# A change to a kernel

A Trainium2 kernel in raw Bass. Each change is traced through the code before it is run; then its result is given, and at the end why.

## The inputs

From the reference program:

~~~python
kernel_name = 'mk_prb_d2_jaxref_r8_1b3f9f'
~~~

The reference program's inputs, by name, type and shape:

~~~text
L0_attn_seq: float32 [4, 256, 256]
L0_attn_w_norm: float32 [256]
L0_attn_w_qkv: float32 [256, 6144]
L0_attn_w_out: float32 [2048, 256]
L0_attn_pm: float32 [2, 32, 16, 64]
L0_ffn_weight: float32 [256, 256]
L0_ffn_bias: float32 [256]
L0_ffn_ln_gamma: float32 [256]
L0_ffn_ln_beta: float32 [256]
L1_attn_w_qkv: float32 [2560, 256]
L1_attn_w_o: float32 [256, 2048]
L1_ffn_w_fc: float32 [1024, 256]
L1_ffn_w_proj: float32 [256, 1024]
~~~

## The kernel

This version passes the check below. Parts that the changes do not touch are left out, as marked.

~~~python
from contextlib import ExitStack
import numpy as np
import concourse.bass as bass
from concourse import mybir
F32 = mybir.dt.float32
F32R = mybir.dt.float32r
BF16 = mybir.dt.bfloat16
ALU = mybir.AluOpType
ACT = mybir.ActivationFunctionType
AX = mybir.AxisListType
P = 128
B, SEQ, DIM = 4, 256, 256
KC = DIM // P
H, DH = 32, 64
HKV = 4
HG = H // HKV
HC = H * DH // P
QKV1 = (H + 2 * HKV) * DH
FF = 4 * DIM
# ... lines 20 to 25 left out
RING = 6
ITS = B * HKV
UNITS = 6
N_UNITS = ITS * UNITS
# ... lines 30 to 46 left out
    return c
ORDER = ([("wq0T", j) for j in range(HC // 2)] + [("yT0", b) for b in range(B)]
# ... lines 49 to 55 stand in the diff
            "out0": "dve", "fcT": "act", "yT1": "dve"}
HI = {u: sum(w in ("qkvT", "yT1") for w, _ in ORDER[:n + 1]) for u, n in UNIT.items()}
def released(engine, n):
    return sum(RELEASES[what] == engine for what, _ in ORDER[:n + 1])
def build(nc, seq, w_qkv0, w_out0, pm, w_ffn0, bias0, w_qkv1, w_o1, w_fc, w_proj, vec, const, out):
    with ExitStack() as ctx:
        def sb(name, shape, dt=F32):
            return ctx.enter_context(nc.sbuf_tensor(name, shape, dt))
        def sem(name):
            return ctx.enter_context(nc.semaphore(name))
        bank = [ctx.enter_context(nc.psum_tensor(f"bank{i}", [P, 512], F32)) for i in range(8)]
# ... lines 67 to 81 left out
        winv = sb("winv", [P, 4])
        neg_magic = sb("neg_magic", [P, 1])
        table_use = sb("table_use", [P, 2])
# ... lines 85 to 89 left out
        def at(name, offset, shape, dt=F32):
            ends[0] = max(ends[0], offset + 4 * int(np.prod(shape[1:])))
            return nc.alloc_sbuf_tensor_at(name, shape, dt, offset=base + offset)
        K = 1024
        y0 = at("y0", 0, [P, B, 2, DIM])
        qkvT = [at(f"qkvT_{w}", 20 * K * i, [P, KC, QKV1], F32R) for i, w in enumerate(("hi", "lo"))]
# ... lines 96 to 98 left out
        woT = [at(f"woT_{w}", 72 * K + 16 * K * i, [P, HC, DIM], F32R) for i, w in enumerate(("hi", "lo"))]
# ... lines 100 to 103 left out
        wout0 = at("wout0", 88 * K, [P, HC, DIM])
        wq0 = at("wq0", 104 * K, [P, KC, H * DH])
# ... lines 106 to 127 stand in the diff
        ffn0T = at("ffn0T", 174 * K, [P, KC, DIM], F32R)
        pmn = at("pmn", 176 * K, [H, 2, 2, 2, DH])
# ... lines 130 to 135 left out
        ld = {n: sem("ld_" + n) for n in ("x", "cst", "vec", "bias", "pm", "ffn0", "wout", "qkv", "o", "fc", "proj", "rope")}
        ld_wq0 = [sem(f"ld_wq0_{i}") for i in range(WQ0_PIECES)]
        s_dve = sem("s_dve")
        filled = sem("filled")
        rel = {"act": sem("rel_act"), "dve": sem("rel_dve")}
# ... lines 141 to 143 left out
        const_done = sem("const_done")
        y0_done, y1_done = sem("y0_done"), sem("y1_done")
        sum_in, sum_out = sem("sum_in"), sem("sum_out")
        tern0, tern_fc, tern_proj = sem("tern0"), sem("tern_fc"), sem("tern_proj")
        lo0_done, y1_last = sem("lo0_done"), sem("y1_last")
        proj_full, proj_copied = sem("proj_full"), sem("proj_copied")
        zeroed, pm_full, blk_done = sem("zeroed"), sem("pm_full"), sem("blk_done")
        gT_done, g_T = sem("gT_done"), sem("g_T")
        g_mm, g_done, m_full, m_done = sem("g_mm"), sem("g_done"), sem("m_full"), sem("m_done")
# ... lines 153 to 159 stand in the diff
        raw_done, rope_done, split_done = sem("raw_done"), sem("rope_done"), sem("split_done")
        turn_landed = [sem(f"turn_landed{i}") for i in range(2)]
        placed = [sem(f"placed{i}") for i in range(2)]
        s_full, s_max, s_exp, t_full, t_hi, t_lo, pv_done = (sem(n) for n in
                                                             ("s_full", "s_max", "s_exp", "t_full", "t_hi", "t_lo", "pv_done"))
        v_hi, v_done, rs_done, s_norm, o_hi, o_done = sem("v_hi"), sem("v_done"), sem("rs_done"), sem("s_norm"), sem("o_hi"), sem("o_done")
# ... lines 166 to 189 stand in the diff
        def has_landed(engine, n):
            engine.wait_ge(placed[n % 2], 16 * sum(moves(m) for m in range(n % 2, n + 1, 2)))
        def rotated(n):
            return 2 * n + 1
        def filled_by(engine, f):
            b, n = PLACE[f]
            engine.wait_ge(full[b], n + 1)
            return bank[b]
# ... lines 198 to 203 stand in the diff
            c, h = ((1, 0), (1, 2), (0, 0), (0, 4), (1, 4), (1, 6))[u]
            return c, 2 if c else 4, h, P * (1 + c)
        def unit_columns(u):
            c, heads, h, _ = unit_heads(u)
            return slice(8 * c + h, 8 * c + h + heads)
        GROUPS = ((0, 1), (2,), (3,), (4, 5))
# ... lines 210 to 219 left out
            return [w[:, j:j + 2, P * c:P * c + P] for w in oT[it % 2]]
        def group_bank():
# ... lines 222 to 238 stand in the diff
        def norm1(engine, b):
            for t in (2 * b, 2 * b + 1):
# ... lines 241 to 244 left out
        def _(sp):
# ... lines 246 to 251 left out
            for i in range(WQ0_PIECES):
                sp.dma_start(wq0[:, :, piece * i:piece * i + piece],
                             wq0_cols[:, :, piece * i:piece * i + piece]).then_inc(ld_wq0[i], 16)
                if i == 0:
                    sp.dma_start(x[:, :, :, :], seq.rearrange("b (p e) d -> p b e d", e=2)).then_inc(ld["x"], 16)
            sp.dma_start(nat_ffn0[:, :, :], w_ffn0.rearrange("(c p) i -> p c i", p=P)).then_inc(ld["ffn0"], 16)
            sp.dma_start(nat_fc[:, :, :], w_fc.rearrange("(c p) n -> p c n", p=P)).then_inc(ld["fc"], 16)
            sp.dma_start(nat_proj[:, :, :], w_proj.rearrange("(c p) n -> p c n", p=P)).then_inc(ld["proj"], 16)
# ... lines 260 to 266 stand in the diff
                sp.wait_ge(raw_done, n + 1)
                if n >= 2:
                    sp.wait_ge(rope_done, rotated(n - 2))
                d = DH // 2
                for at_row in range(0, P, DH):
                    lower, upper = slice(at_row, at_row + d), slice(at_row + d, at_row + DH)
                    sp.dma_start(turned[lower, n % 2, :], raw[upper, n % 2, :]).then_inc(turn_landed[n % 2], 16)
                    sp.dma_start(turned[upper, n % 2, :], raw[lower, n % 2, :]).then_inc(turn_landed[n % 2], 16)
            def place_heads(n):
                what, *which = BLOCKS[n]
# ... lines 277 to 282 stand in the diff
                    b = which[0]
                    if b >= 2:
                        sp.wait_ge(s_full, (b - 1) * HKV * UNITS)
                for w in range(2):
                    for s in range(2):
                        src = split[s][DH * w:DH * w + DH, n % 2, :, :].bitcast(F32)
# ... lines 289 to 306 left out
        def _(act):
            act.dma_start(vecs[:, :, :], vec).then_inc(ld["vec"], 16)
            act.dma_start(m0[2 * H:2 * H + 1, :], bias0.rearrange("(a n) -> a n", a=1)).then_inc(ld["bias"], 16)
            def unit(what, j=0):
                n = UNIT[(what, j)]
                act.wait_ge(filled, n + 1)
                return bank[n % RING]
# ... lines 314 to 316 left out
            for w, blk in enumerate((blk_k, blk_v)):
                own = blk[:, :].rearrange("p (c n) -> p c n", n=68)
# ... lines 319 to 340 left out
            nc.scalar.activation(ffn0T[:, :, :], ps[:, :].rearrange("p (k n) -> p k n", k=KC),
                                 ACT.Identity, bias=neg_magic[:, 0:1]).then_inc(rel["act"], 1)
            def fc_T(j):
                ps = unit("fcT", j)
                nc.scalar.activation(fcT[:, :, 256 * j:256 * j + 256], ps[:, :].rearrange("p (k n) -> p k n", k=KC),
                                     ACT.Identity, bias=neg_magic[:, 0:1]).then_inc(rel["act"], 1)
            act.wait_ge(e_in, 1)
            nc.scalar.activation(small[:, 1, :], small[:, 0, :], ACT.Exp).then_inc(e_out, 1)
# ... lines 349 to 356 stand in the diff
                for k in range(KC):
                    ins = nc.scalar.activation(xT[0][:, k, SEQ * b:SEQ * b + SEQ].rearrange("p (t e) -> p t e", e=2),
                                               ps[:, k, :, :], ACT.Copy)
                ins.then_inc(hi_done, 1)
            for what, j in ORDER[UNIT[("fcT", 2)]:UNIT[("yT1", 2)]]:
                if what == "fcT":
                    fc_T(j)
                elif what == "probT0":
                    ps = unit("probT0")
                    nc.scalar.activation(probT0[0:2 * H, :], ps[0:2 * H, :], ACT.Copy).then_inc(rel["act"], 1)
                elif what == "qkvT":
# ... lines 368 to 382 stand in the diff
                    ins = nc.scalar.activation(ffn_h[t][:, 512 * half:512 * half + 512],
                                               bank[2 * (t % 2) + half][:, :], ACT.Gelu, scale=ffac[:, t, 0:1])
                ins.then_inc(f_gelu, 1)
            def hidden_hi(t, half):
                if 0 <= t < TILES:
                    act.wait_ge(f_T, 2 * t + half + 1)
                    nc.scalar.activation(hT[t % 2][0][:, 4 * half:4 * half + 4, :],
                                         hidden_bank(t, half)[:, :].rearrange("p (k n) -> p k n", k=4),
                                         ACT.Copy).then_inc(f_hi, 1)
            def hidden_y(t):
                act.wait_ge(f_norm, t + 1)
                nc.scalar.activation(ffn_h[t][:, :], ffn_h[t][:, :], ACT.Identity, bias=ffac[:, t, 4:5],
                                     scale=ffac[:, t, 3:4]).then_inc(f_y, 1)
            def proj_hi(j):
# ... lines 397 to 428 stand in the diff
                    act.wait_ge(t_full, n - 2)
                act.wait_ge(s_max, n + 1)
                _, heads, _, wide = unit_heads(u)
# ... lines 432 to 437 left out
            def probs_T(n):
                act.wait_ge(t_full, n + 1)
                if n >= 4:
                    act.wait_ge(pv_done, (n - 4) // UNITS * 4 + GROUP_OF[(n - 4) % UNITS] + 1)
                nc.scalar.activation(probT[0][:, n % 4, :], bank[2 + n % 2][:, :], ACT.Copy).then_inc(t_hi, 1)
# ... lines 443 to 451 stand in the diff
                    probs(n)
# ... lines 453 to 468 stand in the diff
            def root(a, n):
                pool.wait_ge(root_in, n)
                pool.tensor_tensor(a, a, neg_half[:, 0:a.shape[1], 0:a.shape[2]], ALU.pow).then_inc(root_out, 1)
            def own(ins, n):
                ins.then_inc(rope_done, 1)
                pool.wait_ge(rope_done, n)
# ... lines 475 to 484 left out
            def rope_products(n):
                at = C_KC if BLOCKS[n][0] == "k" else C_QC
                cos, sin = (cst[:, a:a + SEQ].rearrange("p (j t) -> p j t", j=1).to_broadcast([P, 2, SEQ]) for a in (at, at + SEQ))
                whole, half, a, z = (t[:, n % 2, :].rearrange("p (j t) -> p j t", j=2) for t in (raw, turned, rope_a, rope_b))
                pool.wait_ge(raw_done, n + 1)
                pool.tensor_tensor(a, whole, cos, ALU.mult)
                pool.wait_ge(turn_landed[n % 2], 64 * (n // 2 + 1))
                own_done(pool.tensor_tensor(z, half, sin, ALU.mult))
            def rope_sums(n):
                if n >= 2:
                    has_landed(pool, n - 2)
                a, z = (t[:, n % 2, :].rearrange("p (j t) -> p j t", j=2) for t in (rope_a, rope_b))
                hi, lo = (t[:, n % 2, :, :] for t in split)
                pool.tensor_tensor(hi, a, z, ALU.add)
                own_done(pool.tensor_tensor(a, a, z, ALU.add))
# ... lines 500 to 513 stand in the diff
        def _(dve):
            count = [0]
# ... lines 516 to 521 left out
            def unit(what, j=0):
                n = UNIT[(what, j)]
                dve.wait_ge(filled, n + 1)
                return bank[n % RING]
# ... lines 526 to 560 left out
            def ternary(w, inverse):
                link(dve.tensor_scalar(w, w, inverse, 1.0, ALU.mult, ALU.min))
                return dve.tensor_scalar(w, w, -1.0, MAGIC, ALU.max, ALU.add)
# ... lines 564 to 605 left out
            dve.tensor_reduce(wsum[:, 2:3], nat_proj[:, :, :], AX.XY, ALU.add, apply_absolute_value=True).then_inc(sum_in, 1)
            dve.wait_ge(m_full, 1)
            dve.tensor_copy(m0[0:2 * H, :], bank[6][0:2 * H, 0:DIM]).then_inc(m_done, 1)
            dve.wait_ge(sum_out, 2)
            link(dve.tensor_scalar(wscale[:, 2:3], bank[7][:, 2:3], 1.0 / (DIM * FF), None, ALU.mult))
            link(dve.tensor_scalar(winv[:, 2:3], wscale[:, 2:3], EPS_BIT, None, ALU.add))
# ... lines 612 to 618 stand in the diff
            def y1_lo(b):
                ps = unit("yT1", b)[:, :].rearrange("p (k e t) -> p k t e", k=KC, e=2)
                dve.wait_ge(hi_done, HI[("yT1", b)])
                for k in range(KC):
                    at = slice(SEQ * b, SEQ * b + SEQ)
                    ins = dve.tensor_tensor(xT[1][:, k, at].rearrange("p (t e) -> p t e", e=2), ps[:, k, :, :],
                                            xT[0][:, k, at].bitcast(F32).rearrange("p (t e) -> p t e", e=2), ALU.subtract)
                ins.then_inc(rel["dve"], 1)
            for j in range(2):
                qkv_lo(j)
            for what, b in ORDER[UNIT[("out0", 0)]:UNIT[("yT1", 2)]]:
# ... lines 630 to 633 left out
                else:
# ... lines 635 to 639 left out
                    own = slice(2 * b, 2 * b + 2)
# ... lines 641 to 652 left out
            def hidden_stats(t):
                dve.wait_ge(f_gelu, t + 1)
                dve.bn_stats(fstat[:, t, 0:6], ffn_h[t][:, 0:512])
                link(dve.bn_stats(fstat[:, t, 6:12], ffn_h[t][:, 512:1024]))
                link(dve.bn_aggr(fmv[:, t, :], fstat[:, t, :]))
                fm, fv = fmv[:, t, 0:1], fmv[:, t, 1:2]
                ask(ffac[:, t, 1:2], fv, EPS_BIT)
                link(dve.reciprocal(ffac[:, t, 2:3], fv))
                link(dve.tensor_tensor(ffac[:, t, 2:3], ffac[:, t, 2:3], fv, ALU.mult))
            def hidden_factors(t):
                dve.wait_ge(root_out, t + B + 3)
                link(dve.tensor_scalar(ffac[:, t, 3:4], ffac[:, t, 1:2], ffac[:, t, 2:3], wscale[:, 2:3], ALU.mult, ALU.mult))
                dve.tensor_scalar(ffac[:, t, 4:5], ffac[:, t, 3:4], fmv[:, t, 0:1], -1.0, ALU.mult, ALU.mult).then_inc(f_norm, 1)
            def hidden_lo(t, half):
                dve.wait_ge(f_hi, 2 * t + half + 1)
                dve.tensor_tensor(hT[t % 2][1][:, 4 * half:4 * half + 4, :], hidden_bank(t, half)[:, :].rearrange("p (k n) -> p k n", k=4),
                                  hT[t % 2][0][:, 4 * half:4 * half + 4, :].bitcast(F32), ALU.subtract).then_inc(f_lo, 1)
            def ffn_add(t):
                dve.wait_ge(f_out, t + 1)
# ... lines 672 to 713 stand in the diff
                dve.tensor_reduce(neg_max[n // UNITS % 2][:, unit_columns(n % UNITS)],
                                  bank[n % 2][:, :].rearrange("p (h k) -> p h k", h=heads),
                                  AX.X, ALU.max, negate=True).then_inc(s_max, 1)
            def normalise(n):
                dve.wait_ge(s_exp, n + 1)
                _, heads, _, wide = unit_heads(n % UNITS)
                own = unit_columns(n % UNITS)
                par = n // UNITS % 2
# ... lines 722 to 726 left out
            def probs_lo(n):
                dve.wait_ge(t_hi, n + 1)
                hi, lo = (w[:, n % 4, :] for w in probT)
                dve.tensor_tensor(lo, bank[2 + n % 2][:, :], hi.bitcast(F32), ALU.subtract).then_inc(t_lo, 1)
            def heads_lo(it, i):
                dve.wait_ge(o_hi, it * 4 + i + 1)
                hi, lo = group_place(it, i)
                dve.tensor_tensor(lo, group_bank(), hi.bitcast(F32), ALU.subtract).then_inc(o_done, 1)
            def add_out(b):
# ... lines 736 to 742 stand in the diff
                    normalise(n - 1)
                if 2 <= n < N_UNITS + 2:
                    probs_lo(n - 2)
# ... lines 746 to 754 stand in the diff
            def ring(what, j=0):
                n = UNIT[(what, j)]
                if n >= RING:
                    engine = RELEASES[ORDER[n - RING][0]]
                    pe.wait_ge(rel[engine], released(engine, n - RING))
                return bank[n % RING]
            def transposes(ps, blocks):
                for j, a in enumerate(blocks):
                    ins = pe.transpose(ps[:, P * j:P * j + P], a, ident)
                return ins
# ... lines 765 to 808 left out
            ins.then_inc(filled, 1)
            pe.wait_ge(ld["wout"], 16)
            for c in range(HC):
                ins = pe.matmul(bank[6][0:2 * H, 0:DIM], blk_v[:, 64 * c:64 * c + 64], wout0[:, c, :],
                                start=c == 0, stop=c == HC - 1)
# ... lines 814 to 820 stand in the diff
                transposes(ps, [nat_fc[:, c, P * k:P * k + P] for k in range(KC) for c in (2 * j, 2 * j + 1)]).then_inc(filled, 1)
            pe.wait_ge(ld["qkv"], 16)
            qkv_T(0)
            pe.wait_ge(sum_in, 2)
            pe.matmul(bank[7][:, 2:3], ones, wsum[:, 2:3], start=True, stop=True).then_inc(sum_out, 1)
# ... lines 826 to 848 left out
            def y1_T(b):
                ps = ring("yT1", b)
                if b < B - 1:
                    pe.wait_ge(y1_done, b + 1)
                else:
                    pe.wait_ge(y1_last, 1)
                transposes(ps, [y1[:, b, e, P * k:P * k + P] for k in range(KC) for e in range(2)]).then_inc(filled, 1)
# ... lines 856 to 862 left out
            def fc(t):
                if t >= 2:
                    pe.wait_ge(f_gelu, t - 1)
                col = SEQ * (t // 2) + t % 2
                for half in range(2):
                    n = 0
                    for k in range(KC):
                        for s in range(2):
                            ins = pe.matmul(bank[2 * (t % 2) + half][:, :], xT[s][:, k, col:col + 2 * P - 1:2],
                                            fcT[:, k, 512 * half:512 * half + 512], start=n == 0, stop=n == 3)
                            n += 1
                ins.then_inc(f_fc, 1)
            def hidden_T(t, half):
                pe.wait_ge(f_y, t + 1)
                if t == ALONE and half == 1:
                    pe.wait_ge(f_gelu, TILES)
                elif t > ALONE:
                    pe.wait_ge(f_lo, 2 * t + half - 1)
                elif t or half:
                    pe.wait_ge(f_lo, 2 * t + half)
                transposes(hidden_bank(t, half), [ffn_h[t][:, P * k:P * k + P] for k in range(4 * half, 4 * half + 4)]).then_inc(f_T, 1)
            def proj(t):
                pe.wait_ge(f_lo, 2 * t + 2)
                if t >= 1:
                    pe.wait_ge(f_add, t)
                n = 0
                for k in range(FF // P):
                    for s in range(2):
                        ins = pe.matmul(bank[5][:, 0:DIM], hT[t % 2][s][:, k, :], projT[:, k, :],
# ... lines 892 to 907 stand in the diff
                if at >= 2:
                    emptied(pe, FILL[at - 2])
# ... lines 910 to 915 stand in the diff
                        for k in range(KC):
                            at = cols + P * j
                            ins = pe.matmul(bank[place][:, SEQ * j:SEQ * j + SEQ], qkvT[w][:, k, at:at + P],
                                            xT[s][:, k, SEQ * b:SEQ * b + SEQ], start=i == 0, stop=i == 5)
                            i += 1
# ... lines 921 to 926 stand in the diff
                    for s, w in W:
                        for k in range(KC):
                            at = SEQ * b + P * c
                            ins = pe.matmul(bank[place][:, 256 * c:256 * c + 256], xT[s][:, k, at:at + P],
# ... lines 931 to 939 stand in the diff
                        project_heads(f, f[1], H * DH)
                    else:
                        project_values(f, f[1])
            pe.wait_ge(rel["act"], released("act", len(ORDER) - 1))
            pe.wait_ge(rel["dve"], released("dve", UNIT[("yT1", 0)]))
            def proj_T(j):
                if j == 0:
                    pe.wait_ge(tern_proj, 1)
                if j < 2:
                    pe.wait_ge(rel["dve"], released("dve", len(ORDER) - 1))
                else:
# ... lines 951 to 986 stand in the diff
                if u == 0 or u == 3:
                    has_landed(pe, BLOCK["q", it, u // 3])
                if u == 0 and g == 0:
                    has_landed(pe, BLOCK["k", b])
# ... lines 991 to 997 stand in the diff
                    for s in range(2):
                        pe.matmul(ps[:, keys * j:keys * j + keys], qT[it % 2][:, h + j, P * c:P * c + P], kT[b % 2][:, g, s, 0:keys],
# ... lines 1000 to 1002 left out
                          skip_group_check=True).then_inc(s_full, 1)
            def prob_T(n):
# ... lines 1005 to 1010 stand in the diff
                units = [it * UNITS + u for u in GROUPS[i]]
                pe.wait_ge(t_lo, units[-1] + 1)
# ... lines 1013 to 1030 left out
            def project_out(it, half):
# ... lines 1032 to 1038 left out
                for e in range(2):
                    for s, w in W:
                        for j in (2 * half, 2 * half + 1):
                            first = g == 0 and half == 0 and e == 0 and (s, w) == (0, 0) and j == 0
                            final = g == HKV - 1 and half == 1 and e == 1 and (s, w) == (0, 1) and j == 3
                            ins = pe.matmul(bank[BANK_OUT][:, DIM * e:DIM * e + DIM], oT[it % 2][s][:, j, e:e + 2 * P - 1:2],
# ... lines 1045 to 1052 stand in the diff
                if 2 <= n < N_UNITS + 2:
                    prob_T(n - 2)
                if group_at(n):
                    heads_out(*group_at(n))
                if n < N_UNITS:
# ... lines 1058 to 1063 stand in the diff
_VECS = ["L0_ffn_ln_gamma", "L0_ffn_ln_beta", "L0_attn_w_norm"]
def kernel(**inputs):
# ... lines 1066 to 1081 left out
~~~

## The check

Each version is built for the chip and then run in the instruction-level simulator with its race detector on. The run must end, and the outputs must be finite and agree with the reference within bounds. A version can fail by a data race, a semaphore race, a deadlock, NaN or inf, wrong values, a read of memory that it has not written, or a refusal by the build. The simulator fills memory that was never written with NaN and refuses most reads of bytes that still belong to an earlier tile. The race detector takes semaphore waits and drains, with what follows from them, as order. Queue order serves between TensorE's matmuls and transposes, except in the row-tile case below; on another engine it does not order a compute instruction's write after an earlier compute instruction's read, whatever the distance. It also counts as data races, when nothing orders them, two engines on one PSUM bank and 32-partition quadrant, reads included; two matmuls from different row tiles of one tiling mode into one bank and quadrant; and two Pool instructions in which different Q7 cores both read or both write the same 16 partitions, the cores being counted from each operand's start partition. A wait on an engine's compute instruction covers its earlier compute instructions. Most reads of SBUF or PSUM bytes last written under another tensor's name are refused, padding included.

## Change 1, to the kernel above

~~~diff
--- before.py
+++ after.py
@@ -49,7 +49,7 @@
          + [("ffn0T", 0), ("score0", 0)] + [("fcT", j) for j in range(FF // 256)]
          + [("qkvT", 0), ("probT0", 0), ("qkvT", 1)]
          + [("out0", 0), ("out0", 1), ("qkvT", 2), ("out0", 2), ("yT1", 0), ("out0", 3), ("yT1", 1), ("yT1", 2), ("yT1", 3)])
-RING_QKV = 3
+RING_QKV = (8, 0, 1)
 assert len(ORDER) % RING == 0
 UNIT = {key: n for n, key in enumerate(ORDER)}
 RELEASES = {"yT0": "act", "ffn0T": "act", "wq0T": "act", "score0": "dve", "qkvT": "dve", "probT0": "act",
@@ -106,22 +106,22 @@
         y1 = at("y1", 104 * K, [P, B, 2, DIM])
         ffn_h = [at(f"ffn_h{t}", k * K, [P, FF]) for t, k in enumerate((104, 112, 108, 116, 128, 132, 112, 116))]
         oT = [[at(f"oT{i}_{w}", k * K + 4 * K * j, [P, 4, SEQ], F32R) for j, w in enumerate(("hi", "lo"))]
-              for i, k in enumerate((112, 64))]
+              for i, k in enumerate((148, 64))]
         nat_qkv = at("nat_qkv", 120 * K, [P, QKV1 // P, DIM])
         qT = [at(f"qT{i}", 120 * K + 8 * K * i, [P, HG, SEQ], F32R) for i in range(2)]
         raw = at("raw", 136 * K, [P, 2, 512])
         hT = [[at(f"hT{i}_{w}", 140 * K + 8 * K * i + 4 * K * j, [P, FF // P, P], F32R) for j, w in enumerate(("hi", "lo"))]
               for i in range(2)]
-        prob = [at(f"prob{i}", 140 * K + 2 * K * i, [P, 512]) for i in range(3)]
-        probT = [at(f"probT_{w}", k * K, [P, 4, 512], F32R) for w, k in (("hi", 104), ("lo", 146))]
+        prob = [at(f"prob{i}", 56 * K + 2 * K * i, [P, 512]) for i in range(3)]
+        probT = [at(f"probT_{w}", k * K, [P, 4, 512], F32R) for w, k in (("hi", 104), ("lo", 112))]
         yT_full = at("yT_full", 156 * K, [P, B, 512])
         split = [at(f"split_{w}", 156 * K + 4 * K * i, [P, 2, 2, SEQ], F32R) for i, w in enumerate(("hi", "lo"))]
         nat_proj = at("nat_proj", 164 * K, [P, 2, FF])
         rope_a = at("rope_a", 164 * K, [P, 2, 512])
         rope_b = at("rope_b", 168 * K, [P, 2, 512])
         nat_fc = at("nat_fc", 180 * K, [P, FF // P, DIM])
-        nat_o = at("nat_o", 172 * K, [P, 2, H * DH])
-        kT = [at(f"kT{i}", k * K, [P, HKV, 2, SEQ], F32R) for i, k in enumerate((172, 56))]
+        nat_o = at("nat_o", 188 * K, [P, 2, H * DH])
+        kT = [at(f"kT{i}", k * K, [P, HKV, 2, SEQ], F32R) for i, k in enumerate((172, 140))]
         turned = at("turned", 180 * K, [P, 2, 512])
         v = [at(f"v{i}", 188 * K + 4 * DH * 33 * i, [P, 33 * DH], F32R) for i in range(2)]
         nat_ffn0 = at("nat_ffn0", 172 * K, [P, 2, DIM])
@@ -153,7 +153,7 @@
         e_in, e_out, prob0 = sem("e_in"), sem("e_out"), sem("prob0")
         f_fac, f_fc, f_gelu, f_norm, f_y, f_T, f_hi, f_lo, f_out, f_add = (
             sem("f_" + n) for n in ("fac", "fc", "gelu", "norm", "y", "T", "hi", "lo", "out", "add"))
-        sh_full, sh_hi, sh_done = sem("sh_full"), sem("sh_hi"), sem("sh_done")
+        sh_hi, sh_done = sem("sh_hi"), sem("sh_done")
         full = {6: sem("full6"), 7: sem("full7")}
         out_full, out_added = sem("out_full"), sem("out_added")
         v_zero = sem("v_zero")
@@ -166,24 +166,30 @@
         stored = sem("stored")
         block = ctx.enter_context(nc.Block())
         BANK_O, BANK_OUT = 4, 5
+        TILES = 8
+        ALONE = 5
+        STEPS = TILES + 4
         def of_batch(it):
             return it // HKV, it % HKV
         def fills_at(it, u):
             b, g = of_batch(it)
             if u == 5 and it + 2 < ITS:
-                return [("q", it + 2, 0)]
+                return [("q", it + 2, 0)] + ([("k", b + 1)] if g == 1 and b + 1 < B else [])
             if u == 0 and it + 1 < ITS:
                 return [("q", it + 1, 1)]
-            if u == 4 and g == 1 and b + 1 < B:
-                return [("k", b + 1)]
             if u == 4 and g == 2 and b + 1 < B:
                 return [("v", b + 1)]
             return []
-        PREPARE_STEPS = {5: [("k", 0)], 6: [("q", 0, 0)], 8: [("v", 0)], 9: [("q", 0, 1)], 11: [("q", 1, 0)]}
-        FILL = ([f for step in sorted(PREPARE_STEPS) for f in PREPARE_STEPS[step]]
+        SPARE_EARLY = {2: [("qkvT", 5)], 3: [("woT", 0)], 4: [("woT", 3)], 5: [("woT", 6), ("woT", 7)]}
+        SPARE_LATE = {0: [("qkvT", 9), ("qkvT", 2)], 1: [("qkvT", 3), ("qkvT", 4)], 2: [("qkvT", 6), ("qkvT", 7), ("k", 0)],
+                      3: [("woT", 1), ("woT", 2)], 4: [("woT", 4), ("woT", 5), ("q", 0, 0)], 5: [("q", 0, 1)], 6: [("v", 0)],
+                      7: [("q", 1, 0)]}
+        SLOTS_AT = {8: (0,), 9: (1,), 10: (2,), 11: (3,)}
+        FILL = ([f for step in range(TILES) for part in (SPARE_EARLY, SPARE_LATE) for f in part.get(step, ())]
                 + [f for it in range(ITS) for u in range(UNITS) for f in fills_at(it, u)])
+        SHADE = {f: n for n, f in enumerate(f for f in FILL if f[0] in ("qkvT", "woT"))}
         PLACE = {f: (6 + n % 2, n // 2) for n, f in enumerate(FILL)}
-        BLOCKS = [f for f in FILL if f[0] != "v"]
+        BLOCKS = [f for f in FILL if f[0] in ("q", "k")]
         BLOCK = {f: n for n, f in enumerate(BLOCKS)}
         def moves(n):
             return 8 if BLOCKS[n][0] == "k" else 4
@@ -198,6 +204,8 @@
         def emptied(engine, f):
             if f[0] == "v":
                 engine.wait_ge(v_done, f[1] + 1)
+            elif f in SHADE:
+                engine.wait_ge(sh_done, SHADE[f] + 1)
             else:
                 engine.wait_ge(raw_done, BLOCK[f] + 1)
         def unit_heads(u):
@@ -222,17 +230,11 @@
             return bank[BANK_O][:, 0:2 * P].rearrange("p (j q) -> p j q", q=P)
         def v_blocks(par):
             return v[par][:, 0:32 * DH].rearrange("p (g c w z d) -> p g c w z d", g=HKV, c=2, w=2, z=2)
-        TILES = 8
-        ALONE = 5
-        STEPS = TILES + 4
-        SHADE = [("qkvT", j) for j in range(RING_QKV, QKV1 // 256)] + [("woT", j) for j in range(HC // 2)]
-        SHADE_EARLY = {2: (4,), 3: (7,), 4: (10,), 5: (13, 14)}
-        SHADE_LATE = {0: (0, 1), 1: (2, 3), 2: (5, 6), 3: (8, 9), 4: (11, 12)}
         def hidden_bank(t, half):
-            return bank[2 if half and t >= ALONE else 4]
-        def shade_places(n):
-            what, j = SHADE[n]
-            src = bank[6 + n % 2][:, :].rearrange("p (k n) -> p k n", k=2)
+            return bank[3 if half and t >= ALONE else 4]
+        def shade_places(f):
+            what, j = f
+            src = bank[PLACE[f][0]][:, :].rearrange("p (k n) -> p k n", k=2)
             if what == "qkvT":
                 return [w[:, :, 256 * j:256 * j + 256] for w in qkvT], src
             return [w[:, 2 * j:2 * j + 2, :] for w in woT], src
@@ -260,7 +262,6 @@
             sp.dma_start(wout0[:, :, :], w_out0.rearrange("(c p) n -> p c n", p=P)).then_inc(ld["wout"], 16)
             sp.dma_start(nat_qkv[:, :, :], w_qkv1.rearrange("(c p) n -> p c n", p=P)).then_inc(ld["qkv"], 16)
             sp.dma_start(cst[:, C_QC:C_ALL], const[:, C_QC:C_ALL]).then_inc(ld["rope"], 16)
-            sp.wait_ge(filled, UNIT[("out0", B - 1)] + 1)
             sp.dma_start(nat_o[:, :, :], w_o1.rearrange("(c p) n -> p c n", p=P)).then_inc(ld["o"], 16)
             rows = out.rearrange("b (p e) d -> p b e d", e=2)
             def turn_halves(n):
@@ -277,6 +278,8 @@
                 sp.wait_ge(split_done, n + 1)
                 if what == "q":
                     it, half = which
+                    if n < 2:
+                        sp.wait_ge(sh_done, len(SHADE))
                     if it >= 2:
                         sp.wait_ge(s_full, (it - 2) * UNITS + 3 * half + 3)
                 else:
@@ -349,8 +352,8 @@
             fc_T(0)
             fc_T(1)
             def qkv_hi(j):
-                ps = unit("qkvT", j)
-                nc.scalar.activation(qkvT[0][:, :, 256 * j:256 * j + 256], ps[:, :].rearrange("p (k n) -> p k n", k=KC),
+                ps, at = unit("qkvT", j), 256 * RING_QKV[j]
+                nc.scalar.activation(qkvT[0][:, :, at:at + 256], ps[:, :].rearrange("p (k n) -> p k n", k=KC),
                                      ACT.Copy).then_inc(hi_done, 1)
             def y1_hi(b):
                 ps = unit("yT1", b)[:, :].rearrange("p (k e t) -> p k t e", k=KC, e=2)
@@ -368,15 +371,18 @@
                     qkv_hi(j)
                 elif what == "yT1":
                     y1_hi(j)
-            def copies(fills):
+            def empty(fills):
                 for f in fills:
-                    if f[0] == "v":
-                        continue
-                    n = BLOCK[f]
-                    ps = filled_by(act, f)
-                    if n >= 2:
-                        act.wait_ge(rope_done, rotated(n - 2))
-                    nc.scalar.activation(raw[:, n % 2, :], ps[:, :], ACT.Copy).then_inc(raw_done, 1)
+                    if f in SHADE:
+                        filled_by(act, f)
+                        (hi, _), src = shade_places(f)
+                        nc.scalar.activation(hi, src, ACT.Copy).then_inc(sh_hi, 1)
+                    elif f[0] != "v":
+                        n = BLOCK[f]
+                        ps = filled_by(act, f)
+                        if n >= 2:
+                            act.wait_ge(rope_done, rotated(n - 2))
+                        nc.scalar.activation(raw[:, n % 2, :], ps[:, :], ACT.Copy).then_inc(raw_done, 1)
             def gelu(t):
                 act.wait_ge(f_fc, t + 1)
                 for half in range(2):
@@ -397,32 +403,6 @@
                 act.wait_ge(proj_full, j + 1)
                 nc.scalar.activation(projT[:, 2 * j:2 * j + 2, :], bank[4 + j % 2][:, :].rearrange("p (k n) -> p k n", k=2),
                                      ACT.Identity, bias=neg_magic[:, 0:1]).then_inc(proj_copied, 1)
-            def shade_hi(units):
-                for n in units:
-                    act.wait_ge(sh_full, n + 1)
-                    (hi, _), src = shade_places(n)
-                    nc.scalar.activation(hi, src, ACT.Copy).then_inc(sh_hi, 1)
-            nc.scalar.activation(table_use[:, 0:1], neg_magic[:, :], ACT.Gelu)
-            act.wait_ge(f_fac, 1)
-            for step in range(STEPS):
-                hidden_hi(step - 3, 0)
-                if 0 <= step - 2 < TILES:
-                    hidden_y(step - 2)
-                copies(PREPARE_STEPS.get(step - 1, ()))
-                shade_hi(SHADE_EARLY.get(step, ()))
-                if step == 2:
-                    proj_hi(0)
-                    proj_hi(1)
-                hidden_hi(step - 3, 1)
-                if step < TILES:
-                    gelu(step)
-                if step == 1:
-                    y1_hi(2)
-                    y1_hi(3)
-                if step == 2:
-                    proj_hi(2)
-                    proj_hi(3)
-                shade_hi(SHADE_LATE.get(step, ()))
             def probs(n):
                 it, u = n // UNITS, n % UNITS
                 if n >= 3:
@@ -443,9 +423,7 @@
             def heads_hi(it, i):
                 act.wait_ge(pv_done, it * 4 + i + 1)
                 nc.scalar.activation(group_place(it, i)[0], group_bank(), ACT.Copy).then_inc(o_hi, 1)
-            copies(PREPARE_STEPS.get(STEPS - 1, ()))
-            nc.scalar.activation(table_use[:, 1:2], neg_magic[:, :], ACT.Exp)
-            for n in range(N_UNITS + 3):
+            def slot(n):
                 if 2 <= n < N_UNITS + 2:
                     probs_T(n - 2)
                 if n < N_UNITS:
@@ -453,16 +431,39 @@
                 if group_at(n):
                     heads_hi(*group_at(n))
                 if n < N_UNITS:
-                    copies(fills_at(n // UNITS, n % UNITS))
+                    empty(fills_at(n // UNITS, n % UNITS))
+            nc.scalar.activation(table_use[:, 0:1], neg_magic[:, :], ACT.Gelu)
+            act.wait_ge(f_fac, 1)
+            for step in range(STEPS):
+                hidden_hi(step - 3, 0)
+                if 0 <= step - 2 < TILES:
+                    hidden_y(step - 2)
+                empty(SPARE_EARLY.get(step, ()))
+                if step == 2:
+                    proj_hi(0)
+                    proj_hi(1)
+                hidden_hi(step - 3, 1)
+                if step < TILES:
+                    gelu(step)
+                if step == TILES - 1:
+                    nc.scalar.activation(table_use[:, 1:2], neg_magic[:, :], ACT.Exp)
+                if step == 1:
+                    y1_hi(2)
+                    y1_hi(3)
+                if step == 2:
+                    proj_hi(2)
+                    proj_hi(3)
+                empty(SPARE_LATE.get(step, ()))
+                for n in SLOTS_AT.get(step, ()):
+                    slot(n)
+            for n in range(sum(map(len, SLOTS_AT.values())), N_UNITS + 3):
+                slot(n)
         @block.gpsimd
         def _(pool):
             pool.memset(blk_k[:, :], 0.0).then_inc(zeroed, 1)
             pool.memset(blk_v[:, :], 0.0).then_inc(zeroed, 1)
             pool.wait_ge(zeroed, 2)
             pool.memset(probT0[2 * H:2 * H + 1, :], 1.0).then_inc(zeroed, 1)
-            pool.wait_ge(zeroed, 3)
-            for par in range(2):
-                pool.memset(v[par][:, :].bitcast(F32), 0.0).then_inc(v_zero, 1)
             pool.wait_ge(zeroed, 3)
             pool.memset(neg_half[:, :, :], -0.5).then_inc(zeroed, 1)
             pool.wait_ge(zeroed, 4)
@@ -500,14 +501,27 @@
                 pool.tensor_tensor(lo, a, hi.bitcast(F32), ALU.subtract).then_inc(split_done, 1)
             def tile_root(t):
                 root(ffac[:, t:t + 1, 1:2], t + B + 3)
-            for t in range(TILES - 2):
+            def zero_values(par):
+                pool.wait_ge(sh_done, len(SHADE))
+                own = v[par][:, :].rearrange("p (n d) -> p n d", d=DH)[:, 0:33:2, :]
+                pool.memset(own.bitcast(F32), 0.0).then_inc(v_zero, 1)
+            for t in range(3):
                 tile_root(t)
             pool.wait_ge(ld["rope"], 16)
             rope_products(0)
-            tile_root(TILES - 2)
+            tile_root(3)
             rope_sums(0)
-            tile_root(TILES - 1)
-            for n in range(1, len(BLOCKS)):
+            tile_root(4)
+            rope_products(1)
+            tile_root(5)
+            zero_values(0)
+            rope_sums(1)
+            tile_root(6)
+            rope_products(2)
+            tile_root(7)
+            rope_sums(2)
+            zero_values(1)
+            for n in range(3, len(BLOCKS)):
                 rope_products(n)
                 rope_sums(n)
         @block.vector
@@ -612,7 +626,7 @@
             link(dve.reciprocal(winv[:, 2:3], winv[:, 2:3]))
             def qkv_lo(j):
                 ps = unit("qkvT", j)
-                at = slice(256 * j, 256 * j + 256)
+                at = slice(256 * RING_QKV[j], 256 * RING_QKV[j] + 256)
                 dve.wait_ge(hi_done, HI[("qkvT", j)])
                 dve.tensor_tensor(qkvT[1][:, :, at], ps[:, :].rearrange("p (k n) -> p k n", k=KC),
                                   qkvT[0][:, :, at].bitcast(F32), ALU.subtract).then_inc(rel["dve"], 1)
@@ -672,42 +686,21 @@
                 dve.tensor_tensor(x[:, t // 2, t % 2, :], x[:, t // 2, t % 2, :], bank[5][:, 0:DIM],
                                   ALU.add).then_inc(f_add, 1)
             def values(b):
-                if b == 0:
-                    dve.wait_ge(v_zero, 2)
+                if b < 2:
+                    dve.wait_ge(v_zero, b + 1)
                 val = filled_by(dve, ("v", b))[:, :].rearrange("p (c g d) -> p c g d", c=2, g=HKV)
                 hi, lo = (v_blocks(b % 2)[:, :, :, w, 1, :].rearrange("p g c d -> p c g d") for w in range(2))
                 dve.tensor_copy(hi, val).then_inc(v_hi, 1)
                 dve.wait_ge(v_hi, b + 1)
                 dve.tensor_tensor(lo, val, hi.bitcast(F32), ALU.subtract).then_inc(v_done, 1)
-            def new_values(fills):
-                for what, *which in fills:
-                    if what == "v":
-                        values(*which)
-            def shade_lo(units):
-                for n in units:
-                    dve.wait_ge(sh_hi, n + 1)
-                    (hi, lo), src = shade_places(n)
-                    dve.tensor_tensor(lo, src, hi.bitcast(F32), ALU.subtract).then_inc(sh_done, 1)
-            for step in range(STEPS):
-                t = step - 3
-                if 0 <= t < TILES:
-                    hidden_lo(t, 0)
-                if 1 <= step <= TILES:
-                    hidden_stats(step - 1)
-                if step == 0:
-                    ternary(nat_proj[:, :, :], winv[:, 2:3]).then_inc(tern_proj, 1)
-                if step == 1:
-                    y1_lo(2)
-                    y1_lo(3)
-                shade_lo(SHADE_EARLY.get(step, ()))
-                new_values(PREPARE_STEPS.get(step - 1, ()))
-                if 0 <= t < TILES:
-                    hidden_lo(t, 1)
-                if 1 <= step <= TILES:
-                    hidden_factors(step - 1)
-                if t >= 1:
-                    ffn_add(t - 1)
-                shade_lo(SHADE_LATE.get(step, ()))
+            def empty(fills):
+                for f in fills:
+                    if f in SHADE:
+                        dve.wait_ge(sh_hi, SHADE[f] + 1)
+                        (hi, lo), src = shade_places(f)
+                        dve.tensor_tensor(lo, src, hi.bitcast(F32), ALU.subtract).then_inc(sh_done, 1)
+                    elif f[0] == "v":
+                        values(f[1])
             def maxima(n):
                 dve.wait_ge(s_full, n + 1)
                 _, heads, _, _ = unit_heads(n % UNITS)
@@ -736,7 +729,7 @@
                 dve.wait_ge(out_full, b + 1)
                 dst = x[:, b, :, :]
                 dve.tensor_tensor(dst, dst, bank[BANK_OUT][:, :].rearrange("p (e n) -> p e n", e=2), ALU.add).then_inc(out_added, 1)
-            for n in range(N_UNITS + 3):
+            def slot(n):
                 if n < N_UNITS:
                     maxima(n)
                 if 1 <= n < N_UNITS + 1:
@@ -746,9 +739,32 @@
                 if group_at(n):
                     heads_lo(*group_at(n))
                 if n < N_UNITS:
-                    new_values(fills_at(n // UNITS, n % UNITS))
+                    empty(fills_at(n // UNITS, n % UNITS))
                 if n % (HKV * UNITS) == UNITS - 1 and n >= HKV * UNITS:
                     add_out(n // (HKV * UNITS) - 1)
+            for step in range(STEPS):
+                t = step - 3
+                if 0 <= t < TILES:
+                    hidden_lo(t, 0)
+                if 1 <= step <= TILES:
+                    hidden_stats(step - 1)
+                if step == 0:
+                    ternary(nat_proj[:, :, :], winv[:, 2:3]).then_inc(tern_proj, 1)
+                if step == 1:
+                    y1_lo(2)
+                    y1_lo(3)
+                empty(SPARE_EARLY.get(step, ()))
+                if 0 <= t < TILES:
+                    hidden_lo(t, 1)
+                if 1 <= step <= TILES:
+                    hidden_factors(step - 1)
+                if t >= 1:
+                    ffn_add(t - 1)
+                empty(SPARE_LATE.get(step, ()))
+                for n in SLOTS_AT.get(step, ()):
+                    slot(n)
+            for n in range(sum(map(len, SLOTS_AT.values())), N_UNITS + 3):
+                slot(n)
             add_out(B - 1)
         @block.tensor
         def _(pe):
@@ -814,7 +830,8 @@
             ins.then_inc(m_full, 1)
             def qkv_T(j):
                 ps = ring("qkvT", j)
-                transposes(ps, [nat_qkv[:, c, P * k:P * k + P] for k in range(KC) for c in (2 * j, 2 * j + 1)]).then_inc(filled, 1)
+                transposes(ps, [nat_qkv[:, c, P * k:P * k + P] for k in range(KC)
+                                 for c in (2 * RING_QKV[j], 2 * RING_QKV[j] + 1)]).then_inc(filled, 1)
             for j in range(FF // 256):
                 ps = ring("fcT", j)
                 pe.wait_ge(tern_fc, 1)
@@ -892,16 +909,6 @@
                                         start=n == 0, stop=n == 2 * FF // P - 1)
                         n += 1
                 ins.then_inc(f_out, 1)
-            def shade_T(n):
-                if n >= 2:
-                    pe.wait_ge(sh_done, n - 1)
-                what, j = SHADE[n]
-                if what == "qkvT":
-                    blocks = [nat_qkv[:, c, P * k:P * k + P] for k in range(KC) for c in (2 * j, 2 * j + 1)]
-                else:
-                    pe.wait_ge(ld["o"], 16)
-                    blocks = [nat_o[:, k, P * c:P * c + P] for c in (2 * j, 2 * j + 1) for k in range(2)]
-                transposes(bank[6 + n % 2], blocks).then_inc(sh_full, 1)
             W = [(0, 0), (1, 0), (0, 1)]
             def next_place(f):
                 at = FILL.index(f)
@@ -910,6 +917,8 @@
                 return PLACE[f][0]
             def project_heads(f, b, cols):
                 place = next_place(f)
+                if f == ("q", 1, 0):
+                    pe.wait_ge(sh_done, len(SHADE))
                 for j in range(2):
                     i = 0
                     for s, w in W:
@@ -921,6 +930,8 @@
                 ins.then_inc(full[place], 1)
             def project_values(f, b):
                 place = next_place(f)
+                if b == 0:
+                    pe.wait_ge(sh_done, len(SHADE))
                 cols = (H + HKV) * DH
                 for c in range(2):
                     i = 0
@@ -931,9 +942,20 @@
                                             qkvT[w][:, k, cols:cols + HKV * DH], start=i == 0, stop=i == 5)
                             i += 1
                 ins.then_inc(full[place], 1)
+            def shade_T(f):
+                place = next_place(f)
+                what, j = f
+                if what == "qkvT":
+                    blocks = [nat_qkv[:, c, P * k:P * k + P] for k in range(KC) for c in (2 * j, 2 * j + 1)]
+                else:
+                    pe.wait_ge(ld["o"], 16)
+                    blocks = [nat_o[:, k, P * c:P * c + P] for c in (2 * j, 2 * j + 1) for k in range(2)]
+                transposes(bank[place], blocks).then_inc(full[place], 1)
             def fill(fills):
                 for f in fills:
-                    if f[0] == "q":
+                    if f in SHADE:
+                        shade_T(f)
+                    elif f[0] == "q":
                         b, g = of_batch(f[1])
                         project_heads(f, b, HG * DH * g + 4 * DH * f[2])
                     elif f[0] == "k":
@@ -951,36 +973,6 @@
                     pe.wait_ge(proj_copied, j - 1)
                 transposes(bank[4 + j % 2], [nat_proj[:, k, P * c:P * c + P] for c in (2 * j, 2 * j + 1)
                                              for k in range(2)]).then_inc(proj_full, 1)
-            for step in range(STEPS):
-                t = step - 3
-                if step == 1:
-                    pe.wait_ge(rel["dve"], released("dve", UNIT[("yT1", 1)]))
-                if t == 0:
-                    pe.wait_ge(proj_copied, FF // 256)
-                if 0 <= t < TILES:
-                    hidden_T(t, 0)
-                if step < TILES:
-                    fc(step)
-                for n in SHADE_EARLY.get(step, ()):
-                    shade_T(n)
-                if step == 2:
-                    proj_T(0)
-                    proj_T(1)
-                if 0 <= t < TILES:
-                    hidden_T(t, 1)
-                if t >= 1:
-                    proj(t - 1)
-                if step == 1:
-                    y1_T(2)
-                    y1_T(3)
-                if step == 2:
-                    proj_T(2)
-                    proj_T(3)
-                for n in SHADE_LATE.get(step, ()):
-                    shade_T(n)
-                if step == min(PREPARE_STEPS):
-                    pe.wait_ge(sh_done, len(SHADE))
-                fill(PREPARE_STEPS.get(step, ()))
             def scores(n):
                 it, u = n // UNITS, n % UNITS
                 b, g = of_batch(it)
@@ -991,7 +983,7 @@
                 if n >= 2:
                     pe.wait_ge(s_exp, n - 1)
                 elif n == 0:
-                    pe.wait_ge(f_gelu, TILES)
+                    pe.wait_ge(f_gelu, TILES - 1)
                 ps = bank[n % 2]
                 c, heads, h, keys = unit_heads(u)
                 for j in range(heads):
@@ -1005,6 +997,10 @@
                 pe.wait_ge(s_norm, n + 1)
                 if n >= 2:
                     pe.wait_ge(t_lo, n - 1)
+                elif n == 0:
+                    pe.wait_ge(f_gelu, TILES)
+                else:
+                    pe.wait_ge(f_lo, 2 * TILES)
                 transposes(bank[2 + n % 2], [prob[n % 3][:, P * j:P * j + P] for j in range(4)]).then_inc(t_full, 1)
             def heads_out(it, i):
                 b, g = of_batch(it)
@@ -1045,8 +1041,7 @@
                                             woT[w][:, 4 * g + j, :], start=first, stop=final, skip_group_check=True)
                 if g == HKV - 1 and half == 1:
                     ins.then_inc(out_full, 1)
-            pe.wait_ge(const_done, 1)
-            for n in range(N_UNITS + 3):
+            def slot(n):
                 it, u = n // UNITS, n % UNITS
                 if n < N_UNITS:
                     scores(n)
@@ -1058,6 +1053,36 @@
                     fill(fills_at(it, u))
                 if it and u in (1, 3):
                     project_out(it - 1, u // 3)
+            pe.wait_ge(const_done, 1)
+            for step in range(STEPS):
+                t = step - 3
+                if step == 1:
+                    pe.wait_ge(rel["dve"], released("dve", UNIT[("yT1", 1)]))
+                if t == 0:
+                    pe.wait_ge(proj_copied, FF // 256)
+                if 0 <= t < TILES:
+                    hidden_T(t, 0)
+                if step < TILES:
+                    fc(step)
+                fill(SPARE_EARLY.get(step, ()))
+                if step == 2:
+                    proj_T(0)
+                    proj_T(1)
+                if 0 <= t < TILES:
+                    hidden_T(t, 1)
+                if t >= 1:
+                    proj(t - 1)
+                if step == 1:
+                    y1_T(2)
+                    y1_T(3)
+                if step == 2:
+                    proj_T(2)
+                    proj_T(3)
+                fill(SPARE_LATE.get(step, ()))
+                for n in SLOTS_AT.get(step, ()):
+                    slot(n)
+            for n in range(sum(map(len, SLOTS_AT.values())), N_UNITS + 3):
+                slot(n)
             project_out(ITS - 1, 1)
 _INS = ["L0_attn_seq", "L0_attn_w_qkv", "L0_attn_w_out", "L0_attn_pm", "L0_ffn_weight", "L0_ffn_bias",
         "L1_attn_w_qkv", "L1_attn_w_o", "L1_ffn_w_fc", "L1_ffn_w_proj"]
~~~

### Trace

1. The hunks, in order.
- `RING_QKV` becomes the tuple `(8, 0, 1)`: ring units qkvT 0..2 carry weight blocks 8, 0, 1.
- Addresses: oT0 112K→148K, prob 140K→56K, probT lo 146K→112K, nat_o 172K→188K, kT1 56K→140K.
- `sh_full` goes; shade work joins FILL on banks 6/7 and `full`.
- k(b+1) moves from u=4 to u=5; `SPARE_*` and `SLOTS_AT` are new; `emptied` gains a shade arm.
- hidden_bank's second bank goes 2→3.
- SP loses its wait before the nat_o load and gains a `sh_done` wait.
- ACT, DVE and PE run slots 0..3 inside steps 8..11.
- Pool zeroes `v` later, even blocks only, and interleaves roots with rope work.
- PE waits change in `scores`, `prob_T`, q(1,0) and v(0); `const_done` is waited for earlier.

2. Block coverage. The ring gives blocks 8, 0, 1. SPARE gives qkvT 9,2,3,4,5,6,7 and woT 0..7, so all ten qkvT blocks and all eight woT blocks are written, and len(SHADE)=15. Keys are columns 2048..2303, block 8; q(0,0) and q(0,1) are blocks 0 and 1. These three projections rely on `pe.wait_ge(rel["dve"], released("dve", UNIT[("yT1", 0)]))`, which lies after all three ring qkvT units. q(1,0) needs block 2 and v(0) needs block 9; both have `pe.wait_ge(sh_done, len(SHADE))`. Every first read has its writer before it.

3. FILL indices: 0 qkvT9, 1 qkvT2, 2 and 3 qkvT3,4, 4 qkvT5, 5 and 6 qkvT6,7, 7 k0, 8..10 woT0,1,2, 11 woT3, 12 and 13 woT4,5, 14 q00, 15 and 16 woT6,7, 17 q01, 18 v0, 19 q10, 20 q11. PE, ACT and DVE walk EARLY then LATE in each step, which is the order of the comprehension. Index 14 waits for woT4's sh_done, 17 for woT6's, 18 for woT7's, 19 for raw_done 3 (q01), 20 for v_done 1. ACT waits `full[b] >= n//2+1`; DVE waits sh_hi. A bank is refilled only after its last reader.

4. nat_o is 188..204K and its load now has no wait. Does it land on something live? The old Pool code memset both v tensors (188K..204.5K) near its start with only `zeroed` before it, and those zeros had to survive to layer 1. Nothing else could live there in between. v now overwrites nat_o: `pool.wait_ge(sh_done, len(SHADE))` follows all woT transposes through full, sh_hi and sh_done. Closed.

5. Zeroing covers blocks 0,2,..,32 of 33. `values` writes the z=1 blocks, the 16 odd ones below 32. All 33 are written under v's name, and DVE waits for v_zero 1 or 2 before its first write to each buffer.

6. nat_qkv is 120..140K, 1K per chunk. raw (136..140K) covers blocks 8 and 9, transposed in the ring and at step 0; its first write follows k0's fill. ffn_h4 and ffn_h5 (128..136K) cover blocks 4..7, transposed by step 2, before fc(4). qT0 covers blocks 0..3, read by step 1. qT1 half 0 (128..132K) is placed after q10's fill at step 7, which follows hidden_T(4) on PE. Half 1 (132..136K) comes from slot 0 of step 8, after hidden_T(5,1). This takes half h to sit at heads 4h, as the `scores` wait on `u // 3` implies. Those chains run through PE and raw_done.

7. nat_proj (164..172K) under rope_a/rope_b: rope_products(0) waits for raw_done 1, hence for k0's fill in LATE step 2, issued after proj_T(3). Turned (180K) follows the fcT transposes likewise.

8. probT lo (112..120K) against ffn_h6/ffn_h7: probs_lo(0) follows t_full 1 from PE slot 2, step 10, after both halves of hidden_T(7). ACT's and DVE's own earlier accesses reach PE through f_norm and f_y. Closed. oT0 (148..156K) is hT1; its first write follows pv_done, which needs unit 1's t_lo and so prob_T(1) in slot 3, after proj(7). kT1 (140..148K) is hT0; k1 is filled in slot 11.

9. prob (56..62K) is first written at step 8. Is the buffer beneath it still read then? The lines placing xT, fcT and projT are left out. If it is fcT, fc(7) precedes scores(0) on PE and s_full covers it; projT there would race with proj(5..7). The printed lines do not decide this.

10. PSUM. fc(6) uses banks 0/1, fc(7) 2/3. scores(0) and scores(1) need gelu(6): f_gelu 7, enough. hidden_T(5,1) enters bank 3 after f_gelu 8. For t=6 the waits are f_lo 11 (bank 4 free of tile 5 half 0) and 12 (bank 3 free). prob_T(0), bank 2, waits for f_gelu 8; prob_T(1), bank 3, waits for f_lo 16, given by DVE in step 10. Bank 4 is free by the same f_lo 16. Bank 5: ffn_add(7) precedes probs_lo(1) on DVE, whose t_lo PE needs before heads_out. No collision on the printed waits.

11. Could Pool's order deadlock? Root 3 is wanted by DVE in step 4; products(0) before it needs ACT's step 2. Root 5 is wanted in step 6; products(1) before it needs q00's copy from step 4. Root 6 is wanted in step 7; zero_values(0) needs sh_done 15, from DVE EARLY step 5. Root 7 is wanted in step 8; products(2) needs q01's copy of step 5. values(0) in step 6 needs only v_zero 1. SP's wait for 15 is met at step 5. The SP loop is left out, but neither turn(2) nor place(1) needs anything from steps later than 6. No cycle appears.

12. Slots 0..3: scores(2) needs s_exp 1 from ACT step 8; probs(3) needs t_full 1 from PE step 10. `maxima(0)` follows root 7, which does not wait for a slot. The last Gelu is at step 7, before the Exp preload. `const_done` is not incremented in the printed step loops; its producer is left out.

13. The moved k: at it=1, u=5 the fills are q(3,0), k1, needed at it=4. For k2 the SP wait is s_full 24, far behind slot 35. Parity counts use `moves(m)` over the new BLOCKS, and rope_sums(n) waits for block n-2, so placed totals cannot mix.

14. Block 8 is now the first qkvT write, at 8K, 18K, 28K and 38K, where layer-0 tensors on left-out lines might still be live. y0 ends at 8K, so it is not touched; nothing printed shows a conflict.

15. No fault follows from the printed lines. The riskiest visible access is the v memset over nat_o, closed by `pool.wait_ge(sh_done, len(SHADE))`. The residual risk is a data race from the unseen placements in steps 9 and 14. The forecast is a pass.

Verdict before the run: it passes the check (chance of passing: 79 in 100).

### Result

The version passed the check. It also gave the right result on a Trainium2 chip.

## Why change 1 passed

A near version deadlocked:

~~~text
DeadlockException: Deadlock detected!
simulate(): machine quiescent with 22 timeline(s) still parked — deadlock:
  core 0 I-163: parked on SemWait { wait: SyncWait { sync_type: semaphore, id: 166, ant_name: Some("raw_done"), wait_mode: sem_ge_imm, wait_value: Some(4), wait_reg: None }, receive_overhead_ns: 0 }
  core 0 I-1797: parked on SemWait { wait: SyncWait { sync_type: semaphore, id: 123, ant_name: Some("root_in"), wait_mode: sem_ge_imm, wait_value: Some(13), wait_reg: None }, receive_overhead_ns: 35 }
[cut]
~~~

From that version to this one:

~~~diff
--- before.py
+++ after.py
@@ -515,7 +515,7 @@
             rope_products(1)
             tile_root(5)
+            zero_values(0)
             rope_sums(1)
             tile_root(6)
-            zero_values(0)
             rope_products(2)
             tile_root(7)
~~~

The easiest place to break is Pool's queue, which mixes `tile_root` with `zero_values`. DVE calls `values(0)` in step 6 (`6: [("v", 0)]`), where it waits for `v_zero` 1. It asks for root 6 only in step 7, through `hidden_stats(6)`. Here `zero_values(0)` stands before `rope_sums(1)` and `tile_root(6)`. Its own wait, `sh_done` 15, is met by DVE's early part of step 5, and root 5 ahead of it is asked for in step 6 before `values(0)`. Pool therefore always reaches the memset.

The near version put the memset after `tile_root(6)`. Pool I-1797 parks on `root_in` 13, which is t+B+3 with t=6 and B=4. DVE, likely in `values(0)`, waits for the memset behind that root, and so never asks for it. The park on `raw_done` 4 follows: PE's `hidden_T(4, 1)` needs `f_lo` 9 from DVE's step 7, so q(1,0) is never filled and ACT never copies it.

The deciding rule comes from the code and the message: an engine runs its waits in program order, so Pool must raise `v_zero` before waiting on a request that DVE makes only afterwards. The old kernel cleared both `v` tensors before any root of the feed-forward tiles, so the cycle could not form.

The trace in hindsight. The forecast was right. Step 11 decided it: it has root 6 wanted in step 7, `values(0)` in step 6 needing `v_zero` 1, and `sh_done` 15 met in step 5. It did not say that the memset must precede root 6, and step 15 named that same memset, over nat_o, as the riskiest access, but for a race and not for its place in Pool's queue. Steps 9 and 14 left placements on left-out lines open; the simulator pass settles them for the checker, and the chip run gave the right result. Step 4 inferred what lives under `v` from the old zeros, step 6 took half h to sit at heads 4h from the `u // 3` wait, and step 12 left the producer of `const_done` unseen.

To carry over. When an early memset is moved into a queue that also serves another engine's requests, check that it stands before the first request which that engine makes only after waiting for the memset.
